# A change to a kernel

A Trainium2 kernel in Tile. Each change is traced through the code before it is run; then its result is given, and at the end why.

## The inputs

From the reference program:

~~~python
kernel_name = 'mk_adj_preln_d4_adj_512_9f3484'
~~~

The reference program's inputs, by name, type and shape:

~~~text
x: float32 [3327, 512]
adj: int32 [3327, 3327]
L0_gnn_W: float32 [8, 512, 64]
L0_gnn_a1: float32 [8, 64]
L0_gnn_a2: float32 [8, 64]
L1_gnn_W: float32 [512, 512]
L1_gnn_a_l: float32 [4, 128]
L1_gnn_a_r: float32 [4, 128]
L2_gnn_W: float32 [512, 512]
L2_gnn_a: float32 [1, 8, 128]
L3_gnn_W_self: float32 [512, 512]
L3_gnn_b_self: float32 [512]
L3_gnn_W_nb: float32 [512, 512]
L3_gnn_b_nb: float32 [512]
L3_gnn_W_comb: float32 [1024, 512]
L3_gnn_b_comb: float32 [512]
~~~

## The kernel

This version passes the check below. Parts that the changes do not touch are left out, as marked.

~~~python
from contextlib import ExitStack
import concourse.bass as bass
import concourse.tile as tile
from concourse import mybir
from concourse.masks import make_identity
from concourse._compat import with_exitstack
F32 = mybir.dt.float32
BF16 = mybir.dt.bfloat16
I32 = mybir.dt.int32
U32 = mybir.dt.uint32
FP8 = mybir.dt.float8e4
F32R = mybir.dt.float32r
AF = mybir.ActivationFunctionType
ALU = mybir.AluOpType
AX = mybir.AxisListType
PSUM = bass.MemoryType.PSUM
DRAM = bass.MemoryType.DRAM
P = 128
EPS = 1e-5
SLOPE = 0.2
S_MIN = 1e-35
BIG = 2.0 ** 30
S2_MAX = 30.0
S_CLIP = 40.0
GP_ON_DVE = [(5, 12, 19), tuple(range(18, 26)), (4, 9, 14, 19, 24)]
KIND = "bssvv"
@with_exitstack
def tile_gnn(ctx: ExitStack, tc: tile.TileContext, x, adj, W0, a01, W1, al, ar, W2, a2,
             Ws, bs, Wn, bn, Wc, bc, out):
    nc = tc.nc
    N, D = x.shape
    NT = (N + P - 1) // P
    KC = D // P
    main = ctx.enter_context(ExitStack())
    def pn(t):
        return min(P, N - t * P)
    PER = 4
    chunks = [(t, min(PER, NT - t)) for t in range(0, NT, PER)]
    where = {t0 + k: (c, k) for c, (t0, n) in enumerate(chunks) for k in range(n)}
    JG = [(0, 6), (6, 6), (12, 6), (18, 4), (22, 4)]
    JM = max(n for _, n in JG)
    jwhere = {j0 + i: (g, i) for g, (j0, n) in enumerate(JG) for i in range(n)}
    heads = [8, 4, 8]
    WMAX = PER * P
    const = main.enter_context(tc.tile_pool(name="const", bufs=1))
    dram = main.enter_context(tc.tile_pool(name="scratch", bufs=1, space=DRAM))
    ps = main.enter_context(tc.tile_pool(name="ps", bufs=2, space=PSUM))
    accs = main.enter_context(tc.tile_pool(name="accs", bufs=4, space=PSUM))
    ident = const.tile([P, P], F32, name="ident")
    make_identity(nc, ident)
    identb = const.tile([P, P], BF16, name="identb")
    nc.vector.tensor_copy(identb, ident)
    negI = const.tile([P, P], F32, name="negI")
    nc.vector.tensor_scalar(negI, ident, -1.0, None, op0=ALU.mult)
    ones_row = const.tile([16, P], F32, name="ones_row")
    nc.vector.memset(ones_row, 1.0)
    neghalf = const.tile([P, 1], F32, name="neghalf")
    nc.vector.memset(neghalf, -0.5)
    deg2 = const.tile([P, NT], F32, name="deg2")
    nc.vector.memset(deg2, 2.0)
    rdeg2 = const.tile([P, NT], F32, name="rdeg2")
    bias = const.tile([P, D], F32, name="bias")
    dg1 = const.tile([P, NT, P], FP8, name="dg1")
    flagf = const.tile([1, 1], F32, name="flagf")
    nc.vector.memset(flagf, 0.0)
    A_BUFS = [8, 6, 8]
    xs = [x] + [[dram.tile([n * P, D], F32, name=f"x{l}_{c}") for c, (_, n) in enumerate(chunks)]
                for l in range(1, 4)]
    maskd = [[dram.tile([P, nt, nj, P], FP8, name=f"mask_{c}_{g}") for g, (_, nj) in enumerate(JG)]
             for c, (_, nt) in enumerate(chunks)]
    s1d = [dram.tile([H, NT * P], F32, name=f"s1_{l}") for l, H in enumerate(heads)]
    def dims(l):
        H = heads[l]
        DA = D // H + 1
        AO = -(-(3 * DA + 1) // 8) * 8 if l != 1 else 3 * DA + 1
        return H, DA, AO, 2 * AO
    abd = []
    for l in range(3):
        H, DA, AO, HW = dims(l)
        if l == 1:
            abd.append([dram.tile([H, 2, P, nj, AO], BF16, name=f"ab{l}_{g}") if KIND[g] == "b" else
                        dram.tile([H, 2, P, nj, 2 * DA], F32, name=f"ab{l}_{g}") for g, (_, nj) in enumerate(JG)])
        else:
            abd.append([dram.tile([H, P, nj, HW], BF16, name=f"ab{l}_{g}") for g, (_, nj) in enumerate(JG)])
    y1d = [dram.tile([n * P, D], F32, name=f"y1_{c}") for c, (_, n) in enumerate(chunks)]
    y2d = [dram.tile([P, nj, 2, D], F32, name=f"y2_{g}") for g, (_, nj) in enumerate(JG)]
    Xd = [dram.tile([D, D], F32, name=f"X{i}") for i in range(2)]
    def x_rows(l, t):
        if l == 0:
            return x[t * P:t * P + pn(t), :]
        c, k = where[t]
        return xs[l][c][k * P:k * P + pn(t), :]
    mk = main.enter_context(tc.tile_pool(name="mk", bufs=6))
    work = main.enter_context(ExitStack())
    pre = work.enter_context(tc.tile_pool(name="pre", bufs=2))
    def transposed(src, pool, name, bufs=2, behind=None):
        tp = ps.tile([P, KC, P], F32, name="tp", bufs=2)
        for k in range(KC):
            tr = nc.tensor.transpose(tp[:, k, :], src[:, k * P:(k + 1) * P], ident)
            if k == 0 and behind:
                after(tr, behind)
        dst = pool.tile([P, KC, P], F32, name=name, bufs=bufs)
        nc.scalar.copy(dst, tp)
        return dst
    def after(inst, name):
        tc.add_manual_dep(inst.ins, name, mybir.DependencyInfo(mybir.DependencyClass.NoSync,
                                                               mybir.DependencyReason.SCHED_ONLY))
    stored = {}
    gone = []
    stats = []
    WW = D // 2 + 8
    def load_comb(i):
        wc = pre.tile([P, KC, 2 * WW], F32, name="w")
        wc = wc[:, :, :D]
        ld = nc.sync.dma_start(wc, Wc[i * D:(i + 1) * D, :].rearrange("(c p) o -> p c o", p=P))
        after(ld, stored["gate"])
        return wc
    class Fusion:
        def __init__(self, i, wc):
            self.i, self.wc, self.w = i, wc, {}
            self.w_src, self.b_src = ((Ws, bs), (Wn, bn))[i]
        def load(self, k, behind):
            self.w[k] = pre.tile([P, D], F32, name="xt")
            after(nc.gpsimd.dma_start(self.w[k], self.w_src[k * P:(k + 1) * P, :]), behind)
        def block(self, k, behind):
            w = self.w.pop(k)
            wT = transposed(w, pre, "hT", 2, behind)
            pw = ps.tile([P, D], F32, name="mm")
            for m in range(KC):
                nc.tensor.matmul(pw, wT[:, m, :], self.wc[:, m, :], start=(m == 0), stop=(m == KC - 1))
            nc.scalar.copy(w, pw)
            nc.gpsimd.dma_start(Xd[self.i][k * P:(k + 1) * P, :], w)
        def load_biases(self):
            if self.i == 0:
                after(nc.gpsimd.dma_start(bias, bc.partition_broadcast(P)), stored["gate"])
            self.b = pre.tile([P, KC], F32, name="bv", bufs=1)
            with nc.allow_non_contiguous_dma(reason="512 values"):
                after(nc.gpsimd.dma_start(self.b, self.b_src.rearrange("(c p) -> p c", p=P)), stored["gate"])
        def biases(self, behind):
            pb = ps.tile([P, D], F32, name="mm")
            for m in range(KC):
                mm = nc.tensor.matmul(pb, self.b[:, m:m + 1].to_broadcast([P, P]), self.wc[:, m, :],
                                      start=(m == 0), stop=(m == KC - 1))
                if m == 0:
                    after(mm, behind)
            nc.vector.tensor_add(bias, bias, pb)
    def load_mask(pool, t, g):
        hooks.done += 1
        n = pn(t)
        c, k = where[t]
        j0, nj = JG[g]
        w = min(nj * P, N - j0 * P)
        at = pool.tile([P, JM * P], BF16, name="at", bufs=3)
        if n < P:
# ... lines 155 to 160 left out
        tp = ps.tile([P, 8, P], BF16, name="tp", bufs=2)
        for j in range(nj):
            tr = nc.tensor.transpose(tp[:, j, :], at[:, j * P:(j + 1) * P], identb)
            if j == 0 and gone:
                after(tr, gone[-1])
        st = pool.tile([P, JM, P], FP8, name="st", bufs=3)
        nc.vector.tensor_scalar(st[:, :nj], tp[:, :nj], 0.0, 2.0, op0=ALU.is_gt, op1=ALU.mult, saturate=False)
        if j0 <= t < j0 + nj:
            d = pool.tile([P, P], BF16, name="d", bufs=1)
# ... lines 170 to 172 left out
    def mask_tiles(c, self_loops=False, early=False):
        t0, nt = chunks[c]
        tiles = []
        for g, (j0, nj) in enumerate(JG):
            m = mk.tile([P, PER * JM * P], FP8, name="m")
            v = m[:, :nt * nj * P].rearrange("p (k j i) -> p k j i", k=nt, j=nj)
            ld = nc.sync.dma_start(v, maskd[c][g])
            if early and c == 0:
                after(ld, stored[21])
            if self_loops:
# ... lines 183 to 189 left out
    DH = D // 8
    a_srcs = [a01, (al, ar), (a2[0, :, :DH], a2[0, :, DH:])]
    def open_layer(l):
        L = Layer()
        L.l = l
        L.to_store = []
        if l == 3:
            L.w = []
            for i in range(2):
                w = pre.tile([P, KC, 2 * WW], F32, name="w")[:, :, :D]
# ... lines 200 to 202 left out
        H = heads[l]
        DK = D // H
        H2 = H // 2
        w = pre.tile([P, KC, 2 * WW], F32, name="w")[:, :, :2 * (D // 2 + H)]
        L.w = w.rearrange("p c (f o) -> p c f o", f=2)
        av = []
        for i in range(2):
            av.append(pre.tile([P, 2, H2, DK], F32, name="h"))
# ... lines 211 to 213 left out
        for k in range(KC):
            for f in range(2):
# ... lines 216 to 219 left out
                else:
                    W = (W1, W2)[l - 1]
# ... lines 222 to 224 left out
        for i in range(2):
            for k in range(KC):
                pr = pre.tile([P, 2, H2, DK], F32, name="e" if l or i else "AB", bufs=1)
                (nc.gpsimd if l == 0 and i else nc.vector).tensor_mul(pr, L.w[:, k, :, :D // 2].rearrange("p f (g o) -> p f g o", g=H2), av[i])
                nc.vector.tensor_reduce(L.w[:, k, :, D // 2 + i * H2:D // 2 + (i + 1) * H2], pr, AX.X, ALU.add)
        L.ks2 = pre.tile([P, NT, H], F32, name="ks2")
        L.ns2 = pre.tile([P, NT, H], F32, name="ns2")
        L.s12 = pre.tile([P, NT, 2, H], F32, name="s12", bufs=1)
        nc.vector.memset(L.s12, 0.0)
        return L
    def norm(xt, pool):
        st = pre.tile([P, 6], F32, name="st")
        nc.vector.bn_stats(st, xt)
        mv = pre.tile([P, 4], F32, name="mv")
        stats.append(nc.vector.bn_aggr(mv[:, 0:2], st).ins.name)
        nc.gpsimd.tensor_scalar(mv[:, 2:3], mv[:, 1:2], EPS, None, op0=ALU.add)
        nc.gpsimd.tensor_tensor(mv[:, 2:3], mv[:, 2:3], neghalf, ALU.pow)
        nc.gpsimd.tensor_scalar(mv[:, 3:4], mv[:, 0:1], mv[:, 2:3], -1.0, op0=ALU.mult, op1=ALU.mult)
        h = pool.tile([P, D], F32, name="h", bufs=2)
        nc.scalar.activation(h, xt, AF.Relu, bias=mv[:, 3:4], scale=mv[:, 2:3])
        return h
    def high(v):
        b = v.bitcast(BF16)
        names = "abcd"[:len(v.shape) - 1]
        return b.rearrange(f"p {' '.join(names[:-1])} ({names[-1]} two) -> p {' '.join(names)} two", two=2)[..., 1]
    def pieces(L, t, AB, pool, first):
        l = L.l
        g, jj = jwhere[t]
        H, DA, AO, HW = dims(l)
        o, two = (t % 2, 2) if first else (0, 1)
        if o == 0:
            L.pt = pool.tile([P, H, 2, two, AO] if l == 1 else [P, H, two, HW], BF16, name="pt", bufs=3 if first else 2)
# ... lines 257 to 259 left out
        def dst(s, a):
            if l == 1:
                return pt[:, :, a, o, s * DA:(s + 1) * DA]
            return pt[:, :, o, a * AO + s * DA:a * AO + (s + 1) * DA]
        r = pool.tile([P, 2, H, DA], F32, name="r", bufs=2 if first else 1)
# ... lines 265 to 271 left out
        js = slice(jj + 1 - two, jj + 1)
        if o == two - 1 and l == 1:
            for a in range(2):
                L.to_store.append((abd[l][g][:, a, :, js, :].rearrange("h p j w -> p h j w"), pt[:, :, a]))
        elif first and o == two - 1:
            stored[t] = nc.sync.dma_start(abd[l][g][:, :, js, :].rearrange("h p j w -> p h j w"), pt).ins.name
        elif o == two - 1:
            L.to_store.append((abd[l][g][:, :, js, :].rearrange("h p j w -> p h j w"), pt))
    def project(L, t, hT, pool, first):
# ... lines 281 to 283 left out
        H, DA, AO, HW = dims(l)
        DK, H2 = DA - 1, H // 2
        pws = []
        for f in range(2):
            pw = (accs if first else ps).tile([P, D // 2 + H], F32, name="acc" if first else "mm")
            for k in range(KC):
                L.mm = nc.tensor.matmul(pw, hT[:, k, :], L.w[:, k, f, :], start=(k == 0), stop=(k == KC - 1)).ins.name
            nc.vector.tensor_scalar(L.s12[:n, t, :, f * H2:(f + 1) * H2],
                                    pw[:n, D // 2:].rearrange("p (i h) -> p i h", i=2), -S_CLIP, S_CLIP,
                                    op0=ALU.max, op1=ALU.min)
            pws.append(pw)
        s2 = L.s12[:, t, 1, :]
        AB = pool.tile([P, 2, H, DA], F32, name="AB", bufs=2 if first else 1)
# ... lines 297 to 303 left out
        if l == 1 and KIND[g] != "b":
            for f in range(2):
                hs = slice(f * H2, (f + 1) * H2)
                pt = pool.tile([P, H2, 2, 2, DA], F32R, name="pt", bufs=2)
# ... lines 308 to 318 left out
    def project_last(L, t, hT, i, behind=None):
# ... lines 320 to 322 left out
        pw = ps.tile([P, D], F32, name="mm")
        for k in range(KC):
            mm = nc.tensor.matmul(pw, hT[:, k, :], L.w[i][:, k, :], start=(k == 0), stop=(k == KC - 1))
            if k == 0 and behind:
                after(mm, behind)
        L.mm = mm.ins.name
        if i == 0:
            def add():
                y = pre.tile([P, D], F32, name="AB", bufs=1)
                sm = nc.vector.tensor_add(y, pw, bias)
                if behind:
                    after(sm, stats[-chunks[-1][1]])
                nc.sync.dma_start(y1d[c][kk * P:kk * P + n, :], y[:n])
            if behind:
                return add
            add()
        else:
            pt = pre.tile([P, 2, D], F32R, name="pt")
# ... lines 341 to 343 left out
    def send_s1(L, t, pool, first):
        H = heads[L.l]
        tps = ps.tile([H, P], F32, name="mm" if first else "tp", bufs=2)
        nc.tensor.transpose(tps, L.s12[:, t, 0, :], ident)
        s1t = pool.tile([8, P], F32, name="s1t", bufs=2)
        nc.scalar.copy(s1t[:H], tps)
        (nc.sync if first else nc.gpsimd).dma_start(s1d[L.l][:, t * P:(t + 1) * P], s1t[:H])
    def node_stages(L, t, get_x, pool, first=False):
        q = {}
        late = L.l == 3 and t >= NT - 4
        def s0():
            q["h"] = norm(get_x(), pool)
        def s1():
            behind = (L.mm if t == NT - 1 and not first else gone[-1]) if gone else None
            q["hT"] = transposed(q["h"], mp, "A", A_BUFS[2], behind) if late else transposed(q["h"], pool, "hT", 2, behind)
        def s2():
            if L.l == 3:
                project_last(L, t, q["hT"], 1)
            else:
                project(L, t, q["hT"], pool, first)
        def s3():
            if L.l != 3:
                for to, pt in L.to_store:
                    nc.sync.dma_start(to, pt)
                L.to_store = []
                send_s1(L, t, pool, first)
            elif late:
                left.append(lambda: project_last(L, t, q["hT"], 0, gone[-1]))
            else:
                project_last(L, t, q["hT"], 0)
        return [s0, s1, s2, s3] if first else [s0, lambda: None, s1, s2, s3]
    def close_terms(L):
        l = L.l
        H = heads[l]
        s2v = L.s12[:, :, 1, :].rearrange("p t h -> p h t")
        ex = pre.tile([P, 2 * H], F32, name="ex", bufs=1)
        nc.vector.tensor_reduce(ex[:, :H], s2v, AX.X, ALU.max)
        nc.vector.tensor_reduce(ex[:, H:], s2v, AX.X, ALU.min)
        nc.vector.tensor_scalar(ex[:, H:], ex[:, H:], -1.0, None, op0=ALU.mult)
        tp = ps.tile([2 * H, P], F32, name="tp", bufs=2)
        nc.tensor.transpose(tp, ex, ident)
        m = pre.tile([16, 1], F32, name="mx", bufs=1)
        nc.vector.tensor_reduce(m[:2 * H], tp, AX.X, ALU.max)
        dgm = pre.tile([16, 16], F32, name="dgm", bufs=1)
        nc.vector.tensor_scalar(dgm[:2 * H, :2 * H], ident[:2 * H, :2 * H], m[:2 * H], None, op0=ALU.mult)
        pM = ps.tile([P, 2 * H], F32, name="mm")
        nc.tensor.matmul(pM, ones_row[:2 * H, :], dgm[:2 * H, :2 * H], start=True, stop=True)
        M = pre.tile([P, 2 * H], F32, name="M", bufs=1)
        nc.vector.tensor_copy(M, pM)
        fl = pre.tile([1, 1], F32, name="fl", bufs=1)
# ... lines 394 to 396 left out
        L.c = pre.tile([P, NT, 2, H], F32, name="cpm")
        Mb = M[:, None, :H].to_broadcast([P, NT, H])
        s1v = L.s12[:, :, 0, :]
        uv = pre.tile([P, D], F32, name="e", bufs=1)
# ... lines 401 to 403 left out
        nc.vector.tensor_sub(L.c[:, :, 0, :], v, u)
        nc.vector.scalar_tensor_tensor(L.c[:, :, 0, :], Mb, -1.0, L.c[:, :, 0, :], op0=ALU.mult, op1=ALU.min)
        nc.vector.tensor_add(v, v, Mb)
        nc.vector.tensor_max(v, v, u)
        nc.vector.tensor_scalar(L.c[:, :, 1, :], v, -1.0, None, op0=ALU.mult)
        nc.scalar.activation(L.c, L.c, AF.Exp)
    class Hooks:
        def __init__(self):
            self.masks, self.tiles, self.flying, self.done = [], [], [], 0
        def run(self, every, n, masks=1):
            for st in list(self.flying):
                st.pop(0)()
                if not st:
                    self.flying.remove(st)
            if self.tiles and n % every == 0:
                st = self.tiles.pop(0)
                st.pop(0)()
                self.flying.append(st)
            for _ in range(masks):
                if self.masks:
                    self.masks.pop(0)()
        def drain(self):
            while self.tiles or self.flying:
                self.run(1, 0, 0)
    def real(a, g, ks, th):
        nj = JG[g][1]
        k0, k1 = ks[0], ks[-1] + 1
        t = mp.tile([P, 2, JM, P], F32R, name="t6", bufs=4)
        (nc.scalar.copy if KIND[g] == "s" else nc.vector.tensor_copy)(t[:, :k1 - k0, :nj], th[a][g][:, k0:k1])
        return t
    ahead = {}
    def load_pieces(L, pool, g, h):
        nj = JG[g][1]
        HW = dims(L.l)[3]
        tl = pool.tile([P, JM * HW], BF16, name="ab", bufs=7)
        v = tl[:, :nj * HW].rearrange("p (j w) -> p j w", j=nj)
        return v, nc.sync.dma_start(v, abd[L.l][g][h])
    def attention(L, hooks, open_next, close):
        l = L.l
        H, DA, AO, HW = dims(l)
        DK = DA - 1
        masks = mask_tiles(0, l == 1, l == 0)
        for c, (t0, nt) in enumerate(chunks):
            W = nt * P
            last = c + 1 == len(chunks)
            A = [mp.tile([P, D], F32, name="A", bufs=A_BUFS[l]) for _ in range(nt)]
            hook = 0
            for h in range(H):
                if last and h == H - 1:
                    for k in range(nt):
                        x_last[t0 + k] = load_x(l, t0 + k, mp, "A", A_BUFS[l], behind=gone[-1])
                    fusion = close()
                    if fusion:
                        fusion.load_biases()
                        fusion.load(0, gone[-1])
                        fusion.load(1, gone[-1])
                s1b = rp.tile([P, WMAX], F32, name="s1b", bufs=2)
                nc.sync.dma_start(s1b[:, :W], s1d[l][h, t0 * P:t0 * P + W].partition_broadcast(P))
                ab = []
                for a in range(2 if l == 1 else 1):
                    row = []
                    for g, (_, nj) in enumerate(JG):
                        if l == 1:
                            tl = mp.tile([P, JM * 2 * DA], F32R, name="ab", bufs=7)
                            two = KIND[g] != "b"
                            w = 2 * DA if two else AO
                            v = (tl if two else tl.bitcast(BF16))[:, :nj * w].rearrange("p (j w) -> p j w", j=nj)
                            ld = nc.sync.dma_start(v.bitcast(F32) if two else v, abd[l][g][h, a])
                        else:
                            v, ld = ahead.pop(g) if g in ahead else load_pieces(L, mp if l else bp, g, h)
                        row.append(v)
                    ab.append(row)
                if c == 0 and h == 1:
                    stored["gate"] = ld.ins.name
                    N_ = open_next()
                s1v = s1b[:, :W].rearrange("p (k i) -> p k i", k=nt)
                th, flip = [[], []], []
                for g, (j0, nj) in enumerate(JG):
                    pt = mp.tile([P, PER * JM * P], FP8, name="tht", bufs=11 if l == 1 else 7)
                    gt = pt if l == 1 else mp.tile([P, PER * JM * P], FP8, name="gt", bufs=7)
                    gv = gt[:, :nt * nj * P].rearrange("p (k j i) -> p k j i", k=nt, j=nj)
                    pv = pt[:, :nt * nj * P].rearrange("p (k j i) -> p k j i", k=nt, j=nj)
                    for jj in range(nj):
                        j = j0 + jj
                        if j in GP_ON_DVE[l]:
                            nc.vector.tensor_scalar(gv[:, :, jj, :], s1v, L.ns2[:, j, h:h + 1], 2.0,
                                                    op0=ALU.is_gt, op1=ALU.mult, saturate=False)
                        else:
                            nc.scalar.activation(gv[:, :, jj, :], s1v, AF.Relu, bias=L.ks2[:, j, h:h + 1], scale=BIG,
                                                 saturate=False)
                    flat = "p k j i -> p (k j i)"
                    mu = masks[g].rearrange(flat).bitcast(U32)
                    gu = gt[:, :nt * nj * P].bitcast(U32)
                    pu = pt[:, :nt * nj * P].bitcast(U32)
                    nc.vector.tensor_tensor(pu, gu, mu, ALU.bitwise_and)
                    if l == 1:
                        flip.append((pu, mu))
                    else:
                        nc.vector.tensor_tensor(gu, pu, mu, ALU.bitwise_xor)
                    th[0].append(pv)
                    th[1].append(gv)
                R = mp.tile([P, PER, 2, DA], F32, name="R", bufs=1)
                deg = l == 0 and h == 0
                for a in range(2 if l == 1 else 1):
                    passes = [(range(k0, min(nt, k0 + 2)), range(NT)) for k0 in range(0, nt, 2)]
                    if c == 0 and h == 0 and a == 0:
                        cut = JG[-1][0]
                        passes = [(ks, range(0, cut)) for ks, _ in passes] + [(ks, range(cut, NT)) for ks, _ in passes]
                    acc = {}
                    for ks, js in passes:
                        thr = {}
                        for j in js:
                            g, jj = jwhere[j]
                            if l == 1 and KIND[g] != "b" and g not in thr:
                                thr[g] = real(a, g, ks, th)
                            for k in ks:
                                if j == 0:
                                    acc[k] = accs.tile([P, 512], F32, name="acc")
                                if g in thr:
                                    mm = nc.tensor.matmul(acc[k][:, :2 * DA], thr[g][:, k - ks[0], jj, :], ab[a][g][:, jj, :],
                                                     start=(j == 0), stop=(j == NT - 1), skip_group_check=True)
                                elif l == 1:
                                    mm = nc.tensor.matmul(acc[k][:, :3 * DA], th[a][g][:, k, jj, :], ab[a][g][:, jj, :3 * DA],
                                                     start=(j == 0), stop=(j == NT - 1), skip_group_check=True)
                                else:
                                    o = 1 if deg else 0
                                    nc.tensor.matmul(acc[k][:, :3 * DA + o], th[0][g][:, k, jj, :],
                                                     ab[0][g][:, jj, :3 * DA + o], start=(j == 0), stop=False,
                                                     skip_group_check=True)
                                    mm = nc.tensor.matmul(acc[k][:, AO:AO + 3 * DA + o], th[1][g][:, k, jj, :],
                                                     ab[0][g][:, jj, AO:AO + 3 * DA + o], start=False, stop=(j == NT - 1),
                                                     skip_group_check=True)
                            if j == JG[3][0]:
                                late = mm.ins.name
                        if l == 2 and last and h == H - 1:
                            load_y2(yp, 0, late)
                        if js[-1] != NT - 1:
                            continue
                        for k in ks:
                            if l == 1:
                                nc.vector.tensor_reduce(R[:, k, a, :], acc[k][:, :3 * DA].rearrange("p (s d) -> p d s", s=3),
                                                        AX.X, ALU.add)
                            else:
                                v = acc[k][:, :2 * AO].rearrange("p (a w) -> p a w", a=2)[:, :, :3 * DA]
                                nc.vector.tensor_reduce(R[:, k], v.rearrange("p a (s d) -> p a d s", s=3), AX.X, ALU.add)
                            if deg:
                                n = pn(t0 + k)
                                nc.vector.tensor_reduce(deg2[:n, t0 + k:t0 + k + 1],
                                                        acc[k][:n, 3 * DA:AO + 3 * DA + 1:AO], AX.X, ALU.add)
                        gone.append(mm.ins.name)
                        hooks.run(1 if last else 3, hook, 2 if hook % 2 and c == 0 or hook % 3 == 0 and c else 1)
                        hook += 1
                    if a == 0:
                        for pu, mu in flip:
                            nc.vector.tensor_tensor(pu, pu, mu, ALU.bitwise_xor)
                if c == 0 and h == 0:
                    close_terms(L)
                Rv = R[:, :nt]
                nc.vector.tensor_mul(Rv, Rv, L.c[:, t0:t0 + nt, :, h:h + 1].to_broadcast([P, nt, 2, DA]))
                num = R[:, :, 0, :]
                nc.vector.tensor_add(num[:, :nt], Rv[:, :, 0, :], Rv[:, :, 1, :])
                rc = mp.tile([P, PER, 1], F32, name="rc")
                nc.vector.tensor_scalar(rc[:, :nt], num[:, :nt, DK:DA], S_MIN, None, op0=ALU.max)
                nc.vector.reciprocal(rc[:, :nt], rc[:, :nt])
                for k in range(nt):
                    nc.vector.tensor_scalar(A[k][:, h * DK:(h + 1) * DK], num[:, k, :DK], rc[:, k], None, op0=ALU.mult)
                if deg:
                    dv = slice(t0, t0 + nt)
                    nc.vector.tensor_scalar(rdeg2[:, dv], deg2[:, dv], 2.0, None, op0=ALU.max)
                    nc.vector.reciprocal(rdeg2[:, dv], rdeg2[:, dv])
                if h == H - 2 and not last:
                    while l == 0 and hooks.done < (t0 + nt + chunks[c + 1][1]) * len(JG):
                        hooks.masks.pop(0)()
                    nmasks = mask_tiles(c + 1, l == 1)
            masks = nmasks
            hooks.tiles += [node_stages(N_, t0 + k, lambda t=t0 + k, a=A[k]: finish(l, t, a), pre) for k in range(nt)]
        hooks.run(1, 0, 0)
        fusion = close()
        if fusion:
            for k in range(2):
                fusion.block(k, gone[-1])
            fusion.biases(gone[-1])
        adds = run_left()
        hooks.drain()
        for add in adds:
            add()
        if fusion:
            for k in range(2, KC):
                fusion.load(k, gone[-1])
                fusion.block(k, gone[-1])
        for add in run_left():
            add()
    y2 = []
    def load_y2(pool, g, name=None):
        tl = pool.tile([P, JG[g][1], 2, D], F32R, name=f"y2_{g}", bufs=1)
        ld = nc.gpsimd.dma_start(tl.bitcast(F32), y2d[g])
        if name:
            tc.add_manual_dep(ld.ins, name, mybir.DependencyInfo(mybir.DependencyClass.Sync,
                                                                 mybir.DependencyReason.DATA))
        y2.append(tl)
    x_last = {}
    def load_x(l, t, pool, *name, behind=None):
        n = pn(t)
        xt = pool.tile([P, D], F32, name=name[0], bufs=name[1])
        if n < P:
            st = (nc.gpsimd if behind else nc.vector).memset(xt, 0.0)
            if behind:
                after(st, behind)
        ld = (nc.gpsimd if behind else nc.sync).dma_start(xt[:n], x_rows(l, t))
        if behind:
            after(ld, behind)
        return xt
    def finish(l, t, a):
        n = pn(t)
        xt = x_last.pop(t) if t in x_last else load_x(l, t, pre, "xt", 2)
        e = pre.tile([P, D], F32, name="e", bufs=1)
        nc.scalar.activation(e, a, AF.Relu, scale=-1.0)
        nc.scalar.activation(e, e, AF.Exp, scale=-1.0)
        nc.vector.scalar_tensor_tensor(e, e, -1.0, a, op0=ALU.add, op1=ALU.max)
        nc.gpsimd.tensor_add(xt, xt, e)
        nc.gpsimd.dma_start(x_rows(l + 1, t), xt[:n])
        return xt
    hooks = Hooks()
    def lay_out(pool, *tags):
        for name, n, dt, bufs in tags:
            pool.tile([P, n], dt, name=name, bufs=bufs)
    left = []
    def run_left():
        adds = [project() for project in left]
        left.clear()
        return adds
    rp = work.enter_context(tc.tile_pool(name="rows", bufs=1))
    lay_out(rp, ("s1b", WMAX, F32, 2))
    masking = ExitStack()
    bp = masking.enter_context(tc.tile_pool(name="pieces", bufs=1))
    lay_out(bp, ("ab", JM * 400, BF16, 7))
    ip = masking.enter_context(tc.tile_pool(name="masks", bufs=1))
    with tc.tile_pool(name="first", bufs=1) as fp:
        lay_out(fp, ("pt", 16 * 400, BF16, 3), ("AB", 1040, F32, 2), ("r", 1040, F32, 2), ("hT", D, F32, 2))
        xa = []
        def first_x(t, lead=6):
            while len(xa) < min(NT, t + lead):
                u = len(xa)
                xt = fp.tile([P, D], F32, name="xt", bufs=7)
                if pn(u) < P:
                    nc.vector.memset(xt, 0.0)
                nc.sync.dma_start(xt[:pn(u)], x_rows(0, u))
                xa.append(xt)
            return xa[t]
        first_x(0, 2)
        L = open_layer(0)
        hooks.masks = [lambda t=t, g=g: load_mask(ip, t, g) for t in range(NT) for g in range(len(JG))]
        hooks.tiles = [node_stages(L, t, lambda t=t: first_x(t), fp, True) for t in range(NT)]
        n = 0
        while hooks.tiles or hooks.flying:
            hooks.run(1, 0, 1 if n >= 4 and hooks.done < 20 else 0)
            for g, (j0, nj) in enumerate(JG[:-1]):
                if n == j0 + nj + 2:
                    ahead[g] = load_pieces(L, bp, g, 0)
            n += 1
    A, R = [("A", D, F32, n) for n in A_BUFS], ("R", PER * 2 * 129, F32, 1)
    ab, gt, tht = ("ab", JM * 400, BF16, 7), ("gt", PER * JM * P, FP8, 7), ("tht", PER * JM * P, FP8, 7)
    tags = [[A[0], R, tht, ("gap", 15 * 1024, FP8, 1), gt],
            [A[1], ("ab", JM * 258, F32R, 7), R, ("t6", 2 * JM * P, F32R, 4), tht[:3] + (11,)],
            [A[2], ab, ("R", PER * 2 * 65, F32, 1), tht, gt]]
    hooks.masks = [lambda t=t, g=g: load_mask(ip, t, g) for t in range(NT) for g in range(len(JG))][hooks.done:]
    for l in range(3):
        att = ExitStack()
        if l == 2:
            yp = main.enter_context(tc.tile_pool(name="early", bufs=1, side="right", reuse_waits="tile"))
        mp = att.enter_context(tc.tile_pool(name=f"att{l}", bufs=1, reuse_waits="tile"))
        lay_out(mp, *tags[l])
        nxt = []
        def open_next():
            nxt.extend([open_layer(l + 1), Fusion(l, load_comb(l)) if l < 2 else None])
            return nxt[0]
        def close():
            return nxt[1]
        attention(L, hooks, open_next, close)
        att.close()
        if l == 0:
            masking.close()
        L = nxt[0]
    dm = const.tile([P, 1], F32, name="dm")
    nc.vector.tensor_reduce(dm, deg2, AX.X, ALU.min)
    dt = ps.tile([1, P], F32, name="tp", bufs=2)
    nc.tensor.transpose(dt, dm, ident)
    dr = const.tile([1, 1], F32, name="dr")
    nc.vector.tensor_reduce(dr, dt, AX.X, ALU.min)
    nc.vector.tensor_scalar(dr, dr, 1.0, None, op0=ALU.is_lt)
    nc.vector.tensor_max(flagf, flagf, dr)
    work.close()
    with tc.tile_pool(name="agg", bufs=1, reuse_waits="tile") as op:
# ... lines 697 to 700 left out
        def own_rows(t):
            n = pn(t)
            c, k = where[t]
            y1 = op.tile([P, D], F32, name="y1", bufs=3)
            nc.sync.dma_start(y1[:n], y1d[c][k * P:k * P + n, :])
            xt = op.tile([P, D], F32, name="xo", bufs=3)
            nc.sync.dma_start(xt[:n], x_rows(3, t))
            rows[t] = y1, xt
# ... lines 709 to 713 left out
        for c, (t0, nt) in enumerate(chunks):
            masks = m0 if c == 0 else mask_tiles(c)
            kss = [range(nt)] if c == 0 else [[k] for k in range(nt)]
            for ks in kss:
                acc = {k: accs.tile([P, 512], F32, name="acc") for k in ks}
                for g, (j0, nj) in enumerate(JG):
                    for k in ks:
                        mf = op.tile([P, JM, P], F32R, name="mf", bufs=6)
# ... lines 722 to 725 left out
                        for jj in range(nj):
                            for s in range(2):
                                nc.tensor.matmul(acc[k], mf[:, jj, :], y2[g][:, jj, s, :],
                                                 start=(j0 + jj == 0 and s == 0), stop=(j0 + jj == NT - 1 and s == 1))
                for k in ks:
                    t = t0 + k
# ... lines 732 to 735 left out
                    o = op.tile([P, D], F32, name="o", bufs=3)
# ... lines 737 to 739 left out
    flag = const.tile([1, 1], I32, name="flag")
    nc.vector.tensor_copy(flag, flagf)
    wide = nc.values_load(flag, min_val=0, max_val=1, skip_runtime_bounds_check_because="a comparison gives 0 or 1")
    main.close()
    with tc.If(wide > 0):
        general_path(tc, x, adj, W0, a01, W1, al, ar, W2, a2, Ws, bs, Wn, bn, Wc, bc, out)
DOWN, UP = 2.0 ** -64, 2.0 ** 64
@with_exitstack
def general_path(ctx: ExitStack, tc: tile.TileContext, x, adj, W0, a01, W1, al, ar, W2, a2,
                 Ws, bs, Wn, bn, Wc, bc, out):
    nc = tc.nc
    N, D = x.shape
    NT = (N + P - 1) // P
    KC = D // P
    HD = 8
    DH = D // HD
    DA = DH + 1
    def pn(t):
        return min(P, N - t * P)
    per = 6
    chunks, t0 = [], 0
    n_ch = (NT + per - 1) // per
    for c in range(n_ch):
        n = (NT - t0 + (n_ch - c) - 1) // (n_ch - c)
        chunks.append((t0, n))
        t0 += n
    wid = [min(N, (t0 + n) * P) - t0 * P for t0, n in chunks]
    WMAX = max(n for _, n in chunks) * P
    where = {t0 + k: (c, k) for c, (t0, n) in enumerate(chunks) for k in range(n)}
    def splits(w):
        return [(s, min(512, w - s)) for s in range(0, w, 512)]
    const = ctx.enter_context(tc.tile_pool(name="gp_const", bufs=1))
    dram = ctx.enter_context(tc.tile_pool(name="gp_scratch", bufs=1, space=DRAM))
    ps = ctx.enter_context(tc.tile_pool(name="gp_ps", bufs=2, space=PSUM))
    accs = ctx.enter_context(tc.tile_pool(name="gp_accs", bufs=2, space=PSUM))
    maskT = [const.tile([P, NT, n * P], FP8, name=f"maskT{c}") for c, (_, n) in enumerate(chunks)]
    ident = const.tile([P, P], F32, name="ident")
    make_identity(nc, ident)
    identb = const.tile([P, P], BF16, name="identb")
    nc.vector.tensor_copy(identb, ident)
    ones_b = const.tile([P, 1], BF16, name="ones_b")
    nc.vector.memset(ones_b, 1.0)
    neghalf = const.tile([P, 1], F32, name="neghalf")
    nc.vector.memset(neghalf, -0.5)
    rdeg = const.tile([P, NT], F32, name="rdeg")
    iso = const.tile([P, NT], F32, name="iso")
    xs = [x] + [[dram.tile([n * P, D], F32, name=f"gx{l}_{c}") for c, (_, n) in enumerate(chunks)]
                for l in range(1, 4)]
    def x_rows(l, t):
        if l == 0:
            return x[t * P:t * P + pn(t), :]
        c, k = where[t]
        return xs[l][c][k * P:k * P + pn(t), :]
    def layernorm_relu(pool, l, t):
        n = pn(t)
        xt = pool.tile([P, D], F32, name="xt", bufs=3)
        nc.sync.dma_start(xt[:n], x_rows(l, t))
        st = pool.tile([P, 6], F32, name="st")
        nc.vector.bn_stats(st[:n], xt[:n])
        mv = pool.tile([P, 4], F32, name="mv")
# ... lines 800 to 804 left out
        h = pool.tile([P, D], F32, name="h")
        nc.scalar.activation(h[:n], xt[:n], AF.Relu, bias=mv[:n, 3:4], scale=mv[:n, 2:3])
        return h
    def transposed(pool, src, n, name):
        tp = ps.tile([P, KC, P], F32, name="tp")
        for k in range(KC):
            nc.tensor.transpose(tp[:, k, :n], src[:n, k * P:(k + 1) * P], ident[:n, :n])
        dst = pool.tile([P, KC, P], F32, name=name)
        nc.vector.tensor_copy(dst[:, :, :n], tp[:, :, :n])
        return dst
    att = ExitStack()
    ap_ = att.enter_context(tc.tile_pool(name="gp_att", bufs=1))
    wh = ap_.tile([P, NT, HD, DA], F32, name="wh")
    nc.gpsimd.memset(wh[:, :, :, DH:DA], 1.0)
    s2a = ap_.tile([P, NT, HD], F32, name="s2a")
    nc.vector.memset(s2a, 0.0)
    s2b = ap_.tile([P, NT, HD], F32, name="s2b")
    wmean = ap_.tile([P, D], F32, name="wmean")
    inv_n = ap_.tile([P, P], F32, name="inv_n")
    nc.vector.memset(inv_n, 1.0 / N)
    dg = [ap_.tile([P, NT, P], FP8, name=f"dg{i}") for i in range(2)]
    negI = ap_.tile([P, P], F32, name="negI")
    nc.vector.tensor_scalar(negI, ident, -1.0, None, op0=ALU.mult)
    QT = 7
    def load_mask(pool, t):
# ... lines 830 to 832 left out
        for j0 in range(0, NT, QT):
            nj = min(QT, NT - j0)
            w = min(nj * P, N - j0 * P)
            at = pool.tile([P, QT * P], BF16, name="at", bufs=3)
            if n < P:
# ... lines 838 to 841 left out
            tp = ps.tile([P, 8, P], BF16, name="tp")
# ... lines 843 to 848 left out
    def degree(t):
        n = pn(t)
        c, k = where[t]
        dp = ps.tile([P, 1], F32, name="mm")
        for j in range(NT):
            m = pn(j)
            nc.tensor.matmul(dp[:n], maskT[c][:m, j, k * P:k * P + n], ones_b[:m],
                             start=(j == 0), stop=(j == NT - 1))
        nc.vector.tensor_scalar(iso[:n, t:t + 1], dp[:n], 0.5, None, op0=ALU.is_lt)
        nc.vector.tensor_scalar(rdeg[:n, t:t + 1], dp[:n], 1.0, None, op0=ALU.max)
        nc.vector.reciprocal(rdeg[:n, t:t + 1], rdeg[:n, t:t + 1])
    def set_diagonal(which):
        for t in range(NT):
            c, k = where[t]
            nc.gpsimd.tensor_copy(maskT[c][:, t, k * P:(k + 1) * P], dg[which][:, t, :])
    def exact_maximum(H, pool, u):
        for c, (t0, nt) in enumerate(chunks):
            w_ = wid[c]
            cm = pool.tile([P, per, HD], F32, name="cm")
            for h in range(H):
                run = pool.tile([P, WMAX], F32, name="run", bufs=1)
                nc.vector.memset(run, -0.5)
                for j in range(NT):
                    m = pn(j)
                    z = pool.tile([P, WMAX], F32, name="z", bufs=1)
                    nc.vector.tensor_scalar(z[:m, :w_], maskT[c][:m, j, :w_], 0.5, s2a[:m, j, h:h + 1],
                                            op0=ALU.subtract, op1=ALU.min)
                    nc.vector.tensor_max(run[:m, :w_], run[:m, :w_], z[:m, :w_])
                for k in range(nt):
                    n = pn(t0 + k)
                    tp = ps.tile([P, P], F32, name="tp")
                    nc.tensor.transpose(tp[:n], run[:, k * P:k * P + n], ident)
                    nc.vector.tensor_reduce(cm[:n, k, h:h + 1], tp[:n], AX.X, ALU.max)
            for k in range(nt):
                n = pn(t0 + k)
                tp = ps.tile([HD, P], F32, name="tp")
# ... lines 885 to 887 left out
    def row_terms(l, H, pool, s1, rows):
        u = pool.tile([HD, N], F32, name="u", bufs=1)
        exact_maximum(H, pool, u)
        for s in range(0, N, 512):
            n = min(512, N - s)
            uc, s1c = u[:H, s:s + n], s1[:H, s:s + n]
            nc.vector.tensor_add(uc, uc, s1c)
            cb = pool.tile([HD, 512], F32, name="cb")
            nc.vector.scalar_tensor_tensor(cb[:H, :n], uc, SLOPE, uc, op0=ALU.mult, op1=ALU.max)
            r = pool.tile([HD, 2, 512], F32, name="r")
# ... lines 898 to 901 left out
    def attention(l, H, w_src, a_src):
        DK = D // H
        sub = HD // H
        rows = dram.tile([H, 2, N], F32, name=f"growterms{l}")
        with tc.tile_pool(name=f"gp_pre{l}", bufs=2) as pre:
            w = pre.tile([P, KC, D], F32, name="w", bufs=1)
# ... lines 908 to 910 left out
            wa = pre.tile([P, 2, KC, HD], F32, name="wa", bufs=1)
            with tc.tile_pool(name=f"gp_score{l}", bufs=2) as sp:
                for i in range(2):
                    ab = sp.tile([P, H, DK], F32, name="ab")
                    nc.scalar.dma_start(ab, a_src[i].partition_broadcast(P))
                    for k in range(KC):
                        pr = sp.tile([P, H, DK], F32, name="pr")
                        nc.vector.tensor_mul(pr, w[:, k, :].rearrange("p (g o) -> p g o", g=H), ab)
                        nc.vector.tensor_reduce(wa[:, i, k, :H], pr, AX.X, ALU.add)
            s1 = pre.tile([HD, N], F32, name="s1", bufs=1)
            def project(lp, t, hT):
                n = pn(t)
                pw = ps.tile([P, D], F32, name="mm")
# ... lines 924 to 926 left out
                p2 = ps.tile([P, HD], F32, name="mm")
# ... lines 928 to 931 left out
                p1 = ps.tile([HD, P], F32, name="mm")
# ... lines 933 to 935 left out
            with tc.tile_pool(name=f"gp_ln{l}", bufs=2) as lp:
# ... lines 937 to 949 left out
            if l != 1:
                pm = ps.tile([P, D], F32, name="mm")
# ... lines 952 to 955 left out
            with tc.tile_pool(name=f"gp_rows{l}", bufs=2) as rp:
                row_terms(l, H, rp, s1, rows)
        with tc.tile_pool(name=f"gp_main{l}", bufs=2) as mp:
            def normalise(c, g, acc, A):
                _, nt = chunks[c]
                w_ = wid[c]
                ev = mp.tile([DA, WMAX], F32, name="ev")
                nc.scalar.copy(ev[:, :w_], acc[:DA, :w_])
                tp = ps.tile([P, nt, DA], F32, name="tp")
                for k in range(nt):
                    n = min(P, w_ - k * P)
                    nc.tensor.transpose(tp[:n, k, :], ev[:, k * P:k * P + n], ident[:DA, :DA])
                rc = mp.tile([P, per, 1], F32, name="rc")
# ... lines 969 to 973 left out
            def finish(c, A):
                t0, nt = chunks[c]
                for k in range(nt):
                    t = t0 + k
                    n = pn(t)
                    xt = mp.tile([P, D], F32, name="xt")
# ... lines 980 to 983 left out
                    e = mp.tile([P, D], F32, name="e")
# ... lines 985 to 989 left out
            def groups(c):
                nt = chunks[c][1]
                last = wid[c] - (nt - 1) * P
                return [(0, nt, P)] if last == P else [(0, nt - 1, P), (nt - 1, nt, last)]
            todo = []
            for c, (t0, nt) in enumerate(chunks):
                w_ = wid[c]
                A = mp.tile([P, per, D], F32, name="A", bufs=1)
                for h in range(H):
                    rb = mp.tile([P, 2, WMAX], F32, name="rb")
                    nc.sync.dma_start(rb[:, :, :w_], rows[h, :, t0 * P:t0 * P + w_].partition_broadcast(P))
                    acc = [accs.tile([P, WMAX], F32, name="acc") for _ in range(sub)]
                    for j in range(NT):
                        m = pn(j)
                        y = mp.tile([P, WMAX], F32, name="y", bufs=3)
                        nc.vector.scalar_tensor_tensor(y[:m, :w_], rb[:m, 0, :w_], s2a[:m, j, h:h + 1],
                                                       rb[:m, 1, :w_], op0=ALU.add, op1=ALU.max)
                        nc.vector.scalar_tensor_tensor(y[:m, :w_], maskT[c][:m, j, :w_], 0.5, y[:m, :w_],
                                                       op0=ALU.subtract, op1=ALU.min)
                        p = mp.tile([P, WMAX], F32, name="p", bufs=3)
                        nc.scalar.activation(p[:m, :w_], y[:m, :w_], AF.Exp, bias=s2b[:m, j, h:h + 1], scale=UP)
# ... lines 1011 to 1022 left out
    def head_blocks(w):
        return lambda k: w[:, k * P:(k + 1) * P, :].rearrange("h p o -> p h o")
    def plain_blocks(w):
        return lambda k: w[k * P:(k + 1) * P, None, :]
# ... lines 1027 to 1032 left out
    gp = ctx.enter_context(tc.tile_pool(name="gp_agg", bufs=1))
    wx = [gp.tile([P, KC, D], F32, name=f"wx{i}") for i in range(2)]
    bias = gp.tile([P, D], F32, name="bias")
    with tc.tile_pool(name="gp_fuse", bufs=1) as fp:
        wc = fp.tile([P, 2 * KC, D], F32, name="wc")
        nc.scalar.dma_start(wc, Wc.rearrange("(c p) o -> p c o", p=P))
        b = fp.tile([P, 2, KC], F32, name="b")
        nc.scalar.dma_start(bias, bc.partition_broadcast(P))
        for i, (w_src, b_src) in enumerate(((Ws, bs), (Wn, bn))):
            with nc.allow_non_contiguous_dma(reason="512 values"):
                nc.scalar.dma_start(b[:, i, :], b_src.rearrange("(c p) -> p c", p=P))
            w = fp.tile([P, KC, D], F32, name="w", bufs=2)
            nc.scalar.dma_start(w, w_src.rearrange("(c p) o -> p c o", p=P))
            for k in range(KC):
                wT = transposed(fp, w[:, k, :], P, "wT")
                pw = ps.tile([P, D], F32, name="mm")
# ... lines 1049 to 1051 left out
        pb = ps.tile([P, D], F32, name="mm")
# ... lines 1053 to 1056 left out
    hp = ctx.enter_context(tc.tile_pool(name="gp_hs", bufs=1))
    hs = hp.tile([P, NT, 3, D], BF16, name="hs")
    with tc.tile_pool(name="gp_ln3", bufs=2) as lp:
# ... lines 1060 to 1066 left out
    with tc.tile_pool(name="gp_out", bufs=2) as op:
        def aggregate(t):
            n = pn(t)
            c, k = where[t]
            pa = accs.tile([P, D], F32, name="acc")
            for j in range(NT):
                m = pn(j)
                for s in range(3):
                    nc.tensor.matmul(pa[:n], maskT[c][:m, j, k * P:k * P + n], hs[:m, j, s, :],
                                     start=(j == 0 and s == 0), stop=(j == NT - 1 and s == 2))
            ag = op.tile([P, D], F32, name="ag")
            nc.scalar.activation(ag[:n], pa[:n], AF.Copy, scale=rdeg[:n, t:t + 1])
            return t, ag
        def dense(t, ag):
            n = pn(t)
            tp = ps.tile([P, KC, P], F32, name="tp")
# ... lines 1083 to 1086 left out
            hT = op.tile([P, KC, P], F32, name="hT")
            nc.vector.tensor_copy(hT[:, :, :n], tp[:, :, :n])
            aT = transposed(op, ag, n, "aT")
            po = ps.tile([P, D], F32, name="mm")
            for i, v in enumerate((hT, aT)):
                for k in range(KC):
                    nc.tensor.matmul(po[:n], v[:, k, :n], wx[i][:, k, :],
                                     start=(i == 0 and k == 0), stop=(i == 1 and k == KC - 1))
            xt = op.tile([P, D], F32, name="xt")
            nc.sync.dma_start(xt[:n], x_rows(3, t))
            o = op.tile([P, D], F32, name="o")
# ... lines 1098 to 1100 left out
        held = None
# ... lines 1102 to 1107 left out
_INS = ["x", "adj", "L0_gnn_W", "L0_gnn_a1", "L0_gnn_a2", "L1_gnn_W", "L1_gnn_a_l", "L1_gnn_a_r", "L2_gnn_W",
        "L2_gnn_a", "L3_gnn_W_self", "L3_gnn_b_self", "L3_gnn_W_nb", "L3_gnn_b_nb", "L3_gnn_W_comb", "L3_gnn_b_comb"]
_OUT = ((3327, 512), "float32")
def kernel(**inputs):
# ... lines 1112 to 1118 left out
    for name in _INS:
        a = _np.ascontiguousarray(inputs[name])
        arrays[f"in_{name}_dram"] = a
        args.append(nc.dram_tensor(f"in_{name}_dram", a.shape, _mybir.dt.from_np(a.dtype), kind="ExternalInput").ap())
    out = nc.dram_tensor("out_0_dram", _OUT[0], _mybir.dt.from_np(_np.dtype(_OUT[1])), kind="ExternalOutput").ap()
# ... lines 1124 to 1129 left out
~~~

## The check

Each version is built for the chip and then run in the instruction-level simulator with its race detector on. The run must end, and the outputs must be finite and agree with the reference within bounds. A version can fail by a data race, a semaphore race, a deadlock, NaN or inf, wrong values, a read of memory that it has not written, or a refusal by the build. The simulator fills memory that was never written with NaN and refuses most reads of bytes that still belong to an earlier tile. Tile gives a tile its slot at its first write; tiles of one tag take their slots in the order in which the code first writes them, while other ready work may be reordered; a deadlock over slots is found when the kernel is built. The race detector takes semaphore waits and drains, with what follows from them, as order. Queue order serves between TensorE's matmuls and transposes, except in the row-tile case below; on another engine it does not order a compute instruction's write after an earlier compute instruction's read, whatever the distance. It also counts as data races, when nothing orders them, two engines on one PSUM bank and 32-partition quadrant, reads included; two matmuls from different row tiles of one tiling mode into one bank and quadrant; and two Pool instructions in which different Q7 cores both read or both write the same 16 partitions, the cores being counted from each operand's start partition. A wait on an engine's compute instruction covers its earlier compute instructions. Most reads of SBUF or PSUM bytes last written under another tensor's name are refused, padding included.

## Change 1, to the kernel above

~~~diff
--- before.py
+++ after.py
@@ -35,7 +35,7 @@
     def pn(t):
         return min(P, N - t * P)
     PER = 4
-    chunks = [(t, min(PER, NT - t)) for t in range(0, NT, PER)]
+    chunks = [(0, 4), (4, 4), (8, 4), (12, 4), (16, 4), (20, 3), (23, 3)]
     where = {t0 + k: (c, k) for c, (t0, n) in enumerate(chunks) for k in range(n)}
     JG = [(0, 6), (6, 6), (12, 6), (18, 4), (22, 4)]
     JM = max(n for _, n in JG)
@@ -551,7 +551,7 @@
                                 nc.vector.tensor_reduce(deg2[:n, t0 + k:t0 + k + 1],
                                                         acc[k][:n, 3 * DA:AO + 3 * DA + 1:AO], AX.X, ALU.add)
                         gone.append(mm.ins.name)
-                        hooks.run(1 if last else 3, hook, 2 if hook % 2 and c == 0 or hook % 3 == 0 and c else 1)
+                        hooks.run(2 if last else 3, hook, 2 if hook % 2 and c == 0 or hook % 3 == 0 and c else 1)
                         hook += 1
                     if a == 0:
                         for pu, mu in flip:
~~~

### Trace

1. The diff, hunk by hunk.
   - Hunk 1: `chunks` was six groups of 4 plus `(24, 2)`. It is now five groups of 4 plus `(20, 3)` and `(23, 3)`. It touches `where`, `xs`, `maskd`, `y1d`, the number of `A` tiles, the `acc` tiles (PSUM, 4 buffers), the list `passes`, `stats[-chunks[-1][1]]` and the last-chunk branches.
   - Hunk 2: in the last chunk `hooks.run` takes a tile on every second hook instead of on every hook.

2. Does the new list cover all tiles? N is 3327, so NT is 26, and 5·4+3+3 = 26. There are still seven chunks. `where[22]` stays (5, 2), `where[23]` becomes (6, 0) and `where[25]` (6, 2). The DRAM tensors are sized from the same list. No tile exceeds PER = 4, so `R`, `m`, `gt` and `s1b` fit. Indices close here. `load_mask` and `mask_tiles` are partly left out, but their printed lines index through the same tables.

3. Can the mask loop run out of entries? It pops until `hooks.done` reaches `(t0 + nt + chunks[c + 1][1]) * len(JG)`: 40 at c=0, 115 at c=4, 130 at c=5. There are 26·5 = 130 entries, so the list is not popped when empty.

4. Does every=2 leave tiles unstarted? With nt=3, `passes` is [0,1] and [2], two per head. Layers 0 and 2 then have 16 hooks in the last chunk, and layer 1 has 2·2·4 = 16. Three tiles start at hooks 0, 2 and 4, and `drain` handles the rest. For layer 2, tile 22 starts at hook 4 and makes its late `hT` at hook 6, before `x_last` is made at h=7.

5. Do the 8 slots of tag `A` in layer 2 suffice? Last-chunk `A` takes 3, `hT` of tile 22 takes one and `x_last` three, making 7. `hT` of 23 is the eighth. `hT` of 24 needs a release, and tile 23's `A` has its last read in `finish` before that tile is normalised. No cycle follows from the counts.

6. Do three late projections overfill tag `mm`, which has 2 buffers? The first `run_left` has tile 22 only. The second has 23, 24 and 25, all projected before their adds in the code. The third product needs a slot freed by the first add. That add needs its own product, the single `AB` slot, which the store of an earlier sum frees, and an already issued `bn_aggr`, `stats[-3]`, and it can be scheduled earlier. No cycle closes.

7. What else runs once per pass in the last chunk? Inside `for ks, js in passes`, after the loop over j:
   `if l == 2 and last and h == H - 1: load_y2(yp, 0, late)`.
   Before the change the last chunk had nt=2, so `range(0, 2, 2)` gave one pass and one call. Now `range(0, 3, 2)` gives k0 = 0 and 2, so at h=7 the call is made twice. `late` is set in both passes, at j=18.

8. What does the second call do? `load_y2` makes `pool.tile([P, JG[g][1], 2, D], F32R, name=f"y2_{g}", bufs=1)`, writes it by `nc.gpsimd.dma_start`, and appends it. Both calls use tag `y2_0` in `yp`, which has one slot. After them `y2[0]` is the first tile and `y2[1]` the second, both loaded from `y2d[0]`.

9. When is the first tile released? The last phase reads `y2[g][:, jj, s, :]` for every g in every chunk, so `y2[0]` is read by the matmuls of chunks 0 to 6. Its slot is free only after chunk 6's g=0 matmuls. The second tile's DMA must wait for that slot.

10. Can those matmuls be reached? In chunk 0 `kss` is one group of four, so all four `acc` buffers are taken. Each accumulation runs over g = 0, 1, …, and at g=1 reads `y2[1]`, the second tile. Its data needs the slot, the slot needs chunk 6's reads of `y2[0]`, those need an `acc` slot, and that needs chunk 0 to finish. The cycle holds under reordering, because the four PSUM slots are all held by chunk 0. The second load also stands on the Pool queue, which the Trainium skill describes as strict FIFO, so later Pool work would be held too.

11. Lines 709 to 713, presumably where the other groups are loaded, are left out. Whatever they append lands after index 1, so `y2[1]` stays the second tile. Had it ever been loaded, group 1 would be multiplied with group 0's rows, which are wrong values. That is never reached.

12. Weighing: the cycle over the single `y2_0` slot is certain on every schedule and is met when the build allocates slots. The wrong group would come second. Steps 2 to 6 show no earlier fault. The forecast is a deadlock found by the build.

Verdict before the run: it deadlocks (chance of passing: 3 in 100).

### Result

The version deadlocked.

~~~text
DeadlockException: Deadlock detected!
Tile y2_0_46490 (needed by I-46491, InstDMACopy from kernel.py::599) is waiting for a slot of tag 'y2_0' (without tag= or offset=, a tile's tag is its name) of pool 'early' (bufs=1); all of that tag's slots are held by y2_0_46433.
Tile y1_46943 (needed by I-46944, InstDMACopy from kernel.py::705) is waiting for a slot of tag 'y1' (without tag= or offset=, a tile's tag is its name) of pool 'agg' (bufs=3); all of that tag's slots are held by y1_46667, y1_46671, y1_46675.
Tile xo_46945 (needed by I-46946, InstDMACopy from kernel.py::707) is waiting for a slot of tag 'xo' (without tag= or offset=, a tile's tag is its name) of pool 'agg' (bufs=3); all of that tag's slots are held by xo_46669, xo_46673, xo_46677.
Tile m_46957 (needed by I-46958, InstDMACopy from kernel.py::179) is waiting for a slot of tag 'm' (without tag= or offset=, a tile's tag is its name) of pool 'mk' (bufs=6); all of that tag's slots are held by m_46653, m_46655, m_46657, m_46951, m_46953, m_46955.
Tile mf_46823 (needed by I-46824, InstTensorCopy from kernel.py::725) is waiting for a slot of tag 'mf' (without tag= or offset=, a tile's tag is its name) of pool 'agg' (bufs=6); all of that tag's slots are held by mf_46739, mf_46753, mf_46767, mf_46781, mf_46795, mf_46809.
If the tiles on a line above must be live at the same time, raise bufs= for their tag or give some of them another tag.
  line 1125, in kernel: with _tile.TileContext(nc) as tc:
~~~

## Trying a fix

Steps 7 to 10 already found it: `y2_0_46490` at line 599 is the second pass's load, and `y2_0_46433` holds the only slot of pool `early`. The waits for `y1`, `xo`, `m` and `mf` follow from that stall. The load must occur once, in the final pass.

~~~diff
--- before.py
+++ after.py
@@ -536,5 +536,5 @@
                             if j == JG[3][0]:
                                 late = mm.ins.name
-                        if l == 2 and last and h == H - 1:
+                        if l == 2 and last and h == H - 1 and ks[-1] == nt - 1:
                             load_y2(yp, 0, late)
                         if js[-1] != NT - 1:
~~~

With nt=3 the passes are [0, 1] and [2]; only the second ends at nt - 1, so one tile takes the one slot and `y2[1]` is no longer a copy of group 0. `late` is then j=18's matmul of that final pass, as when there was one pass. No space is added. The message names no stuck tile of `A`, `mm` or `acc`; races and values of the new chunking remain unproved. Chance of passing: 82 in 100.

The patched version passed the check.

The run confirms that, with one load, both hunks together build, end and agree with the reference within bounds; neither hunk was tested alone, and the patched version was not run on a chip. The patch cures the fault and keeps the whole change. The try says that the load must stand in the final pass; the rule asks only that it occur once, and no run shown places it in the first pass instead.

## Why change 1 failed

The rule that decides it: a tag with `bufs=1` has one slot, so a second tile of it must wait until every read of the first is done, and no such read may itself wait on the second tile. The rule comes from Tile's slots, checked while the kernel is built. Before the change a last chunk of two tiles protected these lines: it gave one pass, so the guard without a test on `ks` was enough.

On a chip. The build stops while the instructions are being ordered, so no program exists and nothing reaches a chip.

The trace in hindsight. The forecast was right, by the real cause. Step 7 decided it, by counting two passes for nt = 3; steps 8 to 10 closed the cycle. That cycle holds without step 10's remark on the Pool queue: the build stops before the second load has a slot, so the load never stands on that queue.

The message confirms the single slot and the build as the place. The patched version's pass bears out steps 4 to 6 for this chunk list under the check: hook spacing, tag `A` and tag `mm` raise no fault. Step 11 guessed that the left-out lines load the other groups. Its second fault, group 0's rows standing at `y2[1]`, comes from the same double append, and the patched version does not have it.

To carry over. When a change alters how often a loop runs, here through the size of the last chunk, recount its passes and look for calls inside it that make tiles. A call that fills a `bufs=1` tag may run again only if no use of the earlier tile waits on the later one; a call that also appends to a list read by index shifts the entries after it.
